# Transformer block: windowed grouped-query attention, then a SiLU feed-forward with dequantised weights

A Trainium2 kernel in raw Bass, and a series of changes to it. Each change is traced through the code, then its result is given.

Attention runs as 32 steps, two 512-token halves for each of eight KV heads in two sequences. The Tensor engine projects, scores, transposes and multiplies in PSUM bank pairs; the Scalar engine rounds results to high parts and takes exponentials; the Vector engine forms low parts, softmax statistics and residual sums; Pool splits weights and normalises probabilities. Beside the attention steps, Pool and the Vector engine dequantise the feed-forward weights in 256-column chunks through the two slots of `nf_line`, and SP stores them to DRAM. The feed-forward then runs over seven pairs of weight tiles. Counting semaphores with closed-form thresholds (`times`, `of_pair`) order all engines and protect every reused slot and bank.

## The inputs

The reference program's inputs, by name, type and shape:

~~~text
L0_attn_x: float32 [2, 1024, 512]
L0_attn_wq: float32 [4096, 512]
L0_attn_wk: float32 [1024, 512]
L0_attn_wv: float32 [1024, 512]
L0_attn_wo: float32 [512, 4096]
L0_ffn_gate_q: int32 [1792, 512]
L0_ffn_gate_absmax: float32 [14336]
L0_ffn_up_q: int32 [1792, 512]
L0_ffn_up_absmax: float32 [14336]
L0_ffn_down_q: int32 [512, 1792]
L0_ffn_down_absmax: float32 [14336]
~~~

## The kernel

This version passes the check below. Parts that the changes do not touch are left out, as marked.

~~~python
from contextlib import ExitStack
import concourse.bass as bass
import concourse.mybir as mybir
import numpy as np
F32 = mybir.dt.float32
F32R = mybir.dt.float32r
I32 = mybir.dt.int32
ALU = mybir.AluOpType
ACT = mybir.ActivationFunctionType
AX = mybir.AxisListType
P = 128
BATCH, SEQ, D = 2, 1024, 512
N_KV, GROUP, HD, WINDOW = 8, 4, 128, 64
M_FFN, QBLOCK = 1792, 64
EPS = 1e-5
SCALE = float(HD) ** -0.5
MASKED = -1.0e30
KC = D // P
STEP = 512
TILES = BATCH * SEQ // P
SEQ_TILES = SEQ // P
ITS = BATCH * N_KV
STEPS = 2 * ITS
BLOCKS = STEP // QBLOCK
BANKS = BLOCKS // 2
MT = M_FFN // P
PAIRS = MT // 2
CH = 256
NF_CHUNKS = 3 * D // CH
NF_PER_STEP = NF_CHUNKS // 2
NF_ITS = MT
V_AT, K_AT, Q_AT = 0, KC * HD, 2 * KC * HD
QKV_COLS = Q_AT + KC * GROUP * HD
WO_COLS = GROUP * D
NF_LINES = [
# ... lines 36 to 44 left out
def times(i, c, per, off):
    const = c * per + off
    assert const >= 0
    return const if i is None else i * (2 * per) + const
def of_pair(i, p, per, off):
    return per * p + off if i is None else i * per + (per * p + off)
def build(nc, x, w_qkv, w_o, codes, absmax, out):
    ctx = ExitStack()
    with ctx:
        w_ffn = nc.dram_tensor("w_ffn_dram", (MT, P, 3 * D), F32).ap()
        sems = {}
        def sem(name):
            if name not in sems:
                sems[name] = ctx.enter_context(nc.semaphore(name))
            return sems[name]
        def sb(stack, name, shape, dt=F32):
            return stack.enter_context(nc.sbuf_tensor(name, shape, dt))
# ... lines 62 to 77 left out
        with ExitStack() as att:
# ... lines 79 to 84 left out
            qT = sb(att, "qT", [P, GROUP // 2, BLOCKS, 2, QBLOCK])
            kT = sb(att, "kT", [P, 2, WINDOW + STEP])
            vT = sb(att, "vT", [P, 2, WINDOW + STEP])
            vwin_hi = sb(att, "vwin_hi", [P, BLOCKS, HD], F32R)
            vwin_lo = sb(att, "vwin_lo", [P, BLOCKS, HD], F32R)
            masked_s = sb(att, "masked_s", [P, 2, 4, P])
            probs = sb(att, "probs", [P, 2, 4, P])
            pT_hi = sb(att, "pT_hi", [P, 2, 2, 2 * P], F32R)
            pT_lo = sb(att, "pT_lo", [P, 2, 2, 2 * P], F32R)
            oT_hi = sb(att, "oT_hi", [P, GROUP, STEP], F32R)
            oT_lo = sb(att, "oT_lo", [P, GROUP, STEP], F32R)
            mask = sb(att, "mask", [P, 2, P])
            rowmax = sb(att, "rowmax", [P, 2, 4])
            negmax = sb(att, "negmax", [P, 2, 4])
            rowsum = sb(att, "rowsum", [P, 2, 4])
            rsum = sb(att, "rsum", [P, 2, 4])
        with ExitStack() as ffn:
            x2T = [[sb(ffn, f"x2T{b}_{part}", [P, KC, SEQ], F32R) for part in ("hi", "lo")]
                   for b in range(BATCH)]
            hT_hi = sb(ffn, "hT_hi", [P, 2, TILES * P], F32R)
            hT_lo = sb(ffn, "hT_lo", [P, 2, TILES * P], F32R)
            silu_g = sb(ffn, "silu_g", [P, 2, STEP])
            h_full = sb(ffn, "h_full", [P, 2, STEP])
        def bank_pair(name):
            return [ctx.enter_context(nc.psum_tensor(f"{name}{k}", [P, STEP], F32)) for k in range(2)]
        ps_r, ps_s, ps_p, ps_o = (bank_pair(n) for n in ("ps_r", "ps_s", "ps_p", "ps_o"))
        def o_slot(oT, j):
            return oT[:, :, 2 * QBLOCK * j:2 * QBLOCK * (j + 1)].rearrange("p h (b q) -> p b h q", b=2)
        def o_psum(j):
            return ps_o[j % 2][:].rearrange("p (b h q) -> p b h q", b=2, h=GROUP)
        block = ctx.enter_context(nc.Block())
        @block.sync
        def _(sp):
            def load_x(t0, t1):
                sp.dma_start(resid[:, t0:t1, :],
                             x[P * t0:P * t1, :].rearrange("(t p) d -> p t d", p=P)
                             ).then_inc(sem(f"x_loaded{t0}"), 16)
            def load_qkv(i, it, g):
                sp.wait_ge(sem("wo_split"), times(i, 2 * it, 2, 0))
                sp.dma_start(w_raw[:], w_qkv[g]).then_inc(sem("raw_loaded"), 16)
            def load_wo(i, it, g):
                sp.wait_ge(sem("qkv_split"), times(i, 2 * it, 3, 6))
                sp.dma_start(w_raw[:, 0:WO_COLS], w_o[g]).then_inc(sem("raw_loaded"), 16)
            def nf_place(i, it, m):
                col = m * CH
                return (bass.ds(it if i is None else i + it, 1), slice(col, col + CH))
            def nf_load(i, it, m):
# ... lines 132 to 138 left out
                for half in range(2):
                    sp.dma_start(nf_am[64 * half:64 * half + 64, m % 2, :],
                                 absmax[tile, half, cols].broadcast_to([64, CH])).then_inc(loaded, 16)
            def nf_store(i, it, m):
                tile, cols = nf_place(i, it, m)
                sp.wait_ge(sem("nf_dequantised"), times(i, 2 * it, NF_PER_STEP, m + 1))
                sp.dma_start(w_ffn[tile, :, cols].rearrange("o p c -> (o p) c"),
                             nf_line[:, m % 2, 0, :]).then_inc(sem(f"nf_stored{m % 2}"), 16)
            def iteration(i, it, g, next_g, nf):
                if nf:
                    nf_load(i, it, 0)
                    if i is not None or it:
                        nf_store(i, it - 1, NF_CHUNKS - 1)
                load_wo(i, it, g)
                for m in range(1, NF_CHUNKS) if nf else ():
                    nf_load(i, it, m)
                    if m == NF_CHUNKS - 1 and next_g is not None:
                        load_qkv(i, it + 1, next_g)
                    nf_store(i, it, m - 1)
                if not nf and next_g is not None:
                    load_qkv(i, it + 1, next_g)
# ... lines 160 to 188 left out
        def _(pool):
            pool.memset(ident[:], 0.0).then_inc(sem("ident_zero"), 1)
            pool.wait_ge(sem("ident_zero"), 1)
            pool.affine_select(out=ident[:], in_=ident[:], compare_op=ALU.not_equal, fill=1.0, base=0,
# ... lines 193 to 211 left out
            def waits_end():
                pool.sem_inc(sem("pool_waits"), 1)
            def split_qkv(i, it, at, to):
                last = QKV_COLS // 512
                if i is None and it == 0:
                    pool.wait_ge(sem("raw_loaded" if at else "first_vk_loaded"), 16)
                elif at == 0:
                    pool.wait_ge(sem("raw_loaded"), times(i, 2 * it, 16, 16))
                    if i is not None or it > 0:
                        pool.wait_ge(sem("proj_ready"), times(i, 2 * it, 6, 0))
                for k in range(at, to):
                    cols = slice(512 * k, 512 * k + 512)
                    if k == at:
                        waits_end()
                    pool.tensor_scalar(qkv_hi[:, cols], w_raw[:, cols], 1.0, 0.0, ALU.mult, ALU.add
                                       ).then_inc(sem("qkv_rounded"), 1)
                    pool.wait_ge(sem("qkv_rounded"), times(i, 2 * it, last // 2, k + 1))
                    pool.tensor_tensor(qkv_lo[:, cols], w_raw[:, cols], qkv_hi[:, cols].bitcast(F32),
                                       ALU.subtract).then_inc(sem("qkv_split"), 1)
# ... lines 231 to 242 left out
            def nf_lines(i, it, m):
                q = nf_q[:, m % 2, :]
                pool.wait_ge(sem(f"nf_loaded{m % 2}"), times(i, 2 * it, 72, 48 * (m // 2 + 1)))
                if i is not None or it or m >= 2:
                    pool.wait_ge(sem(f"nf_stored{m % 2}"), times(i, 2 * it, 24, 16 * (m // 2)))
                waits_end()
                L = [nf_line[:, m % 2, j, :] for j in range(8)]
                pool.tensor_scalar(L[3], q, 1.0, -7.0, ALU.mult, ALU.add).then_inc(sem("nf_shifted"), 1)
                pool.tensor_scalar(L[7], q, 1.0, -8.0, ALU.mult, ALU.add).then_inc(sem("nf_shifted"), 1)
                pool.wait_ge(sem("nf_shifted"), times(i, 2 * it, NF_CHUNKS, 2 * (m + 1)))
                waits_end()
                for j in (0, 1, 2, 4, 5, 6):
                    shift, slope, intercept = NF_LINES[j]
                    last = pool.tensor_scalar(L[j], {0: q, 7: L[3], 8: L[7]}[shift], slope, intercept,
                                              ALU.mult, ALU.add)
                last.then_inc(sem("nf_six_lines"), 1)
                pool.wait_ge(sem("nf_six_lines"), times(i, 2 * it, NF_PER_STEP, m + 1))
                waits_end()
                for j in (3, 7):
                    _, slope, intercept = NF_LINES[j]
                    last = pool.tensor_scalar(L[j], L[j], slope, intercept, ALU.mult, ALU.add)
                last.then_inc(sem("nf_lines_done"), 1)
            def normalise(i, c, j):
                pool.wait_ge(sem("rsum_ready"), times(i, c, 4, j + 1))
                p = probs[:, j % 2]
                pool.tensor_tensor(p, p, rsum[:, j % 2, :, None].broadcast_to([P, 4, P]),
                                   ALU.mult).then_inc(sem("normalised"), 1)
            def iteration(i, it, nf, next_nf, last=False):
                c = 2 * it
                for m in range(1, NF_PER_STEP) if nf else ():
                    nf_lines(i, it, m)
                for j in range(BANKS):
                    normalise(i, c, j)
                if nf:
                    nf_lines(i, it, NF_PER_STEP)
                split_wo(i, it)
                for m in range(NF_PER_STEP + 1, NF_CHUNKS) if nf else ():
                    nf_lines(i, it, m)
                if not last:
                    split_qkv(i, it + 1, 0, 2)
                for j in range(BANKS):
                    normalise(i, c + 1, j)
                    if not last:
                        split_qkv(i, it + 1, j + 2, j + 3)
                if next_nf:
                    nf_lines(i, it + 1, 0)
            split_qkv(None, 0, 0, 2)
            split_qkv(None, 0, 2, QKV_COLS // 512)
            nf_lines(None, 0, 0)
            iteration(None, 0, True, True)
# ... lines 293 to 297 left out
            def split_wf(i, off, kinds, name):
                n = 2 * len(kinds)
                waits_end()
                for a, (t, m) in enumerate((t, m) for t in range(2) for m in kinds):
                    raw = wf_raw[:, t, m, :]
                    pool.tensor_scalar(wf_hi[:, t, m, :], raw, 1.0, 0.0, ALU.mult, ALU.add
                                       ).then_inc(sem(name + "_rounded"), 1)
                    pool.wait_ge(sem(name + "_rounded"), (off * n + a + 1) if i is None else i * n + (off * n + a + 1))
                    pool.tensor_tensor(wf_lo[:, t, m, :], raw, wf_hi[:, t, m, :].bitcast(F32),
                                       ALU.subtract).then_inc(sem(name + "_split"), 1)
            def wf_down(i, off):
                split_wf(i, off, (2,), "down")
            def round_h(i, off):
                for n in range(8):
                    tb, t = n // 2, n % 2
                    pool.wait_ge(sem("h_ready"), (8 * off + n + 1) if i is None else i * 8 + (8 * off + n + 1))
                    waits_end()
                    pool.tensor_scalar(hT_hi[:, t, STEP * tb:STEP * tb + STEP], h_full[:, t, :],
                                       1.0, None, ALU.mult).then_inc(sem("h_rounded"), 1)
# ... lines 317 to 319 left out
            with pool.Fori(0, PAIRS - 1) as i:
# ... lines 321 to 323 left out
                split_wf(i, 1, (0, 1), "gateup")
                pool.wait_ge(sem("down_ready"), i * TILES + TILES)
                wf_down(i, 1)
            round_h(None, PAIRS - 1)
        @block.scalar
        def _(act):
            def copy(out_, in_):
                return act.activation(out_, in_, ACT.Copy)
            def stds(t0, t1, n):
                act.wait_ge(sem("var_ready"), n)
                act.wait_ge(sem("eps_ready"), 1)
                act.activation(std[:, t0:t1], meanvar[:, t0:t1, 1], ACT.Sqrt, bias=eps[:, 0:1]
                               ).then_inc(sem("std_ready"), 1)
            def norm_hi(n, hi, ps, at):
                act.wait_ge(sem("xnT_ready"), n + 1)
                copy(hi[:, :, at * P:at * P + P],
                     ps[n % 2][:].rearrange("p (k t) -> p k t", k=KC)).then_inc(sem("xnT_rounded"), 1)
            def norm1_hi(t):
                norm_hi(t, xnT_hi, ps_s, t % SEQ_TILES)
            def norm2_hi(t):
                norm_hi(TILES + t, x2T[t // SEQ_TILES][0], ps_s if t < 4 else ps_r, t % SEQ_TILES)
            def step(i, c, first=False, extra={}):
                u = c % 2
                def point(name):
                    for f, t in extra.get(name, ()):
                        f(t)
                act.wait_ge(sem("proj_ready"), times(i, c, 6, 1))
                if not first:
                    act.wait_ge(sem("vwin_ready"), times(i, c, 2, 0))
                else:
                    act.wait_ge(sem("pad_zero"), 1)
                ps = ps_r[0]
                if u == 0:
                    copy(vT[:, 1, 0:WINDOW], ps[:, STEP - WINDOW:STEP])
                copy(vT[:, u, WINDOW:], ps[:]).then_inc(sem("v_copied"), 1)
                act.wait_ge(sem("proj_ready"), times(i, c, 6, 2))
                if not first:
                    act.wait_ge(sem("score_ready"), times(i, c, 4, 0))
                ps = ps_r[1]
                if u == 0:
# ... lines 364 to 366 left out
                for h in range(GROUP):
                    act.wait_ge(sem("proj_ready"), times(i, c, 6, 3 + h))
                    copy(qT[:, h // 2, :, h % 2, :], ps_r[h % 2][:].rearrange(
                        "p (b q) -> p b q", b=BLOCKS)).then_inc(sem("qk_copied"), 1)
                    k = h
                    if k >= 2:
                        continue
                    act.wait_ge(sem("vwin_ready"), times(i, c, 2, k + 1))
                    if not first:
                        act.wait_ge(sem("pv_ready"), times(i, c, 4, 0))
                    copy(vwin_hi[:, 4 * k:4 * k + 4, :], ps_p[k][:].rearrange("p (w d) -> p w d", w=4)
                         ).then_inc(sem("vwin_rounded"), 1)
                    point(f"query{h}")
                def exps(j):
                    act.wait_ge(sem("negmax_ready"), times(i, c, 4, j + 1))
                    if not first or j >= 2:
                        act.wait_ge(sem("pT_ready"), times(i, c, 4, j - 1))
                    for t in range(4):
                        last = act.activation(probs[:, j % 2, t, :], masked_s[:, j % 2, t, :], ACT.Exp,
                                              bias=negmax[:, j % 2, t:t + 1], scale=SCALE,
                                              accum_out=rowsum[:, j % 2, t:t + 1])
                    last.then_inc(sem("exp_done"), 1)
                def pT(j):
                    act.wait_ge(sem("pT_ready"), times(i, c, 4, j + 1))
                    if not first or j >= 2:
                        act.wait_ge(sem("pv_ready"), times(i, c, 4, j - 1))
                    copy(pT_hi[:, j % 2], ps_p[j % 2][:].rearrange("p (b q) -> p b q", b=2)
                         ).then_inc(sem("pT_rounded"), 1)
                def oT(j):
                    act.wait_ge(sem("pv_ready"), times(i, c, 4, j + 1))
                    if not first:
                        act.wait_ge(sem("out_ready"), times(i, c - 1, 4, j + 1))
                    copy(o_slot(oT_hi, j), o_psum(j)).then_inc(sem("oT_rounded"), 1)
                exps(0)
                exps(1)
                pT(0)
                exps(2)
                pT(1)
                exps(3)
                oT(0)
                pT(2)
                oT(1)
                point("out3")
# ... lines 410 to 414 left out
            def boundary(t):
                return {"out3": [(norm1_hi, t)], "values2": [(norm1_hi, t + 1)],
                        "values3": [(norm1_hi, t + 2), (norm1_hi, t + 3)]}, second_half(t)
            def second_half(t):
                return {"keys": [(norm1_hi, t + 4), (norm1_hi, t + 5)],
                        "query0": [(norm1_hi, t + 6), (norm1_hi, t + 7)]}
            stds(0, 4, 4)
            for t in range(4):
                norm1_hi(t)
            stds(4, SEQ_TILES, SEQ_TILES)
            step(None, 0, True, second_half(0))
            stds(SEQ_TILES, TILES, TILES)
            step(None, 1)
            with act.Fori(0, N_KV - 2) as i:
                step(i, 2)
                step(i, 3)
            step(None, 2 * N_KV - 2)
            before, after = boundary(SEQ_TILES)
            step(None, 2 * N_KV - 1, extra=before)
            step(None, 2 * N_KV, extra=after)
            step(None, 2 * N_KV + 1)
            with act.Fori(0, NF_ITS - N_KV - 1) as i:
                step(i, 2 * N_KV + 2)
                step(i, 2 * N_KV + 3)
            stds(0, SEQ_TILES, TILES + SEQ_TILES)
            for c in range(2 * NF_ITS, STEPS - 1):
                step(None, c)
            step(None, STEPS - 1, extra={"values2": [(norm2_hi, 0)], "values3": [(norm2_hi, 1)]})
            stds(SEQ_TILES, SEQ_TILES + 4, TILES + SEQ_TILES + 4)
            norm2_hi(2)
            norm2_hi(3)
            def silu(i, p, n):
                act.wait_ge(sem("gate_ready"), of_pair(i, p, 8, n + 1))
                if n >= 2:
                    act.wait_ge(sem("h_ready"), of_pair(i, p, 8, n - 1))
                act.activation(silu_g[:, n % 2, :], ps_s[n % 2][:], ACT.Silu
                               ).then_inc(sem("silu_ready"), 1)
# ... lines 452 to 467 left out
        def _(dve):
            def variances(t, n):
                dve.bn_stats(stats[:, t, :], resid[:, t, :]).then_inc(sem("stats_ready"), 1)
                dve.wait_ge(sem("stats_ready"), n + 1)
                dve.bn_aggr(meanvar[:, t, :], stats[:, t, :]).then_inc(sem("var_ready"), 1)
            def rstds(t0, t1, n):
                dve.wait_ge(sem("std_ready"), n)
                dve.reciprocal(rstd[:, t0:t1], std[:, t0:t1]).then_inc(sem("rstd_ready"), 1)
            def normalise(t, n, r):
                dve.wait_ge(sem("rstd_ready"), r)
                if n >= 2:
                    dve.wait_ge(sem("xnT_ready"), n - 1)
                dve.tensor_scalar(xn[:, n % 2, :], resid[:, t, :], meanvar[:, t, 0:1], rstd[:, t:t + 1],
                                  ALU.subtract, ALU.mult).then_inc(sem("xn_ready"), 1)
            def norm_lo(n, lo, hi, ps, at):
                dve.wait_ge(sem("xnT_rounded"), n + 1)
                cols = slice(at * P, at * P + P)
                dve.tensor_tensor(lo[:, :, cols], ps[n % 2][:].rearrange("p (k t) -> p k t", k=KC),
                                  hi[:, :, cols].bitcast(F32), ALU.subtract
                                  ).then_inc(sem("xnT_split"), 1)
            def normalise1(t):
                normalise(t, t, min(t // 4, 2) + 1)
            def norm1_lo(t):
                norm_lo(t, xnT_lo, xnT_hi, ps_s, t % SEQ_TILES)
            def normalise2(t):
                normalise(t, TILES + t, 3 + max(t // 4, 1))
            def norm2_lo(t):
                hi, lo = x2T[t // SEQ_TILES]
                norm_lo(TILES + t, lo, hi, ps_s if t < 4 else ps_r, t % SEQ_TILES)
            def rest(lo, ps, hi):
                return dve.tensor_tensor(lo, ps, hi.bitcast(F32), ALU.subtract)
            def nf_least(i, it, m):
                L = [nf_line[:, m % 2, j, :] for j in range(8)]
                dve.wait_ge(sem("nf_lines_done"), times(i, 2 * it, NF_PER_STEP, m + 1))
                dve.scalar_tensor_tensor(L[0], L[0], 0.0, L[1], ALU.min, ALU.min)
                dve.tensor_tensor(L[2], L[2], L[3], ALU.min)
                dve.scalar_tensor_tensor(L[4], L[4], 0.0, L[5], ALU.max, ALU.max)
                dve.tensor_tensor(L[6], L[6], L[7], ALU.max).then_inc(sem("nf_quarters"), 1)
            def nf_combine(i, it, m):
                L = [nf_line[:, m % 2, j, :] for j in range(8)]
# ... lines 508 to 515 left out
            def step(i, c, nf, first=False, extra={}):
                u = c % 2
                def point(name):
                    for f, t in extra.get(name, ()):
                        f(t)
                def vwin(k):
                    dve.wait_ge(sem("vwin_rounded"), times(i, c, 2, k + 1))
                    w = slice(4 * k, 4 * k + 4)
                    rest(vwin_lo[:, w, :], ps_p[k][:].rearrange("p (w d) -> p w d", w=4),
                         vwin_hi[:, w, :]).then_inc(sem("vwin_split"), 1)
                def softmax(j):
                    dve.wait_ge(sem("score_ready"), times(i, c, 4, j + 1))
                    if not first or j >= 2:
                        dve.wait_ge(sem("exp_done"), times(i, c, 4, j - 1))
                    m = mask[:, 0:2] if u == 0 and j == 0 else mask[:, 1:2].broadcast_to([P, 2, P])
                    s = masked_s[:, j % 2]
                    dve.tensor_tensor(s.rearrange("p (b g) k -> p b g k", b=2),
                                      ps_s[j % 2][:].rearrange("p (b g k) -> p b g k", b=2, g=2),
                                      m[:, :, None, :].broadcast_to([P, 2, 2, P]),
                                      ALU.add).then_inc(sem("masked"), 1)
                    dve.wait_ge(sem("masked"), times(i, c, 4, j + 1))
                    dve.tensor_reduce(rowmax[:, j % 2, :], s, AX.X, ALU.max).then_inc(sem("max_ready"), 1)
                    dve.wait_ge(sem("max_ready"), times(i, c, 4, j + 1))
                    dve.tensor_scalar(negmax[:, j % 2, :], rowmax[:, j % 2, :], -SCALE, None, ALU.mult
                                      ).then_inc(sem("negmax_ready"), 1)
                def recip(j):
                    dve.wait_ge(sem("exp_done"), times(i, c, 4, j + 1))
                    if not first or j >= 2:
                        dve.wait_ge(sem("normalised"), times(i, c, 4, j - 1))
                    dve.reciprocal(rsum[:, j % 2, :], rowsum[:, j % 2, :]).then_inc(sem("rsum_ready"), 1)
                def pT(j):
                    dve.wait_ge(sem("pT_rounded"), times(i, c, 4, j + 1))
                    rest(pT_lo[:, j % 2], ps_p[j % 2][:].rearrange("p (b q) -> p b q", b=2), pT_hi[:, j % 2]
                         ).then_inc(sem("pT_split"), 1)
                def oT(j):
                    dve.wait_ge(sem("oT_rounded"), times(i, c, 4, j + 1))
                    rest(o_slot(oT_lo, j), o_psum(j), o_slot(oT_hi, j)).then_inc(sem("oT_split"), 1)
                def add_out(k):
                    if not first:
                        residual(i, c, k)
                def nf_part(k):
                    if nf:
                        (nf_combine if k % 2 else nf_least)(i, c // 2, u * NF_PER_STEP + k // 2)
                point("start")
                nf_part(0)
                nf_part(1)
                vwin(0)
                vwin(1)
                nf_part(2)
                nf_part(3)
                nf_part(4)
                softmax(0)
                softmax(1)
                add_out(0)
                recip(0)
                softmax(2)
                recip(1)
                softmax(3)
                add_out(1)
                pT(0)
                nf_part(5)
                recip(2)
                pT(1)
                add_out(2)
                recip(3)
                oT(0)
                pT(2)
                oT(1)
                add_out(3)
                point("out3")
                pT(3)
                oT(2)
                point("values2")
                oT(3)
                point("values3")
            def residual(i, c, k):
                dve.wait_ge(sem("out_ready"), times(i, c - 1, 4, k + 1))
                u = (c - 1) % 2
                seq = 0 if c - 1 < STEPS // 2 else SEQ_TILES
                r = resid[:, seq + 4 * u + k, :]
                dve.tensor_tensor(r, ps_r[k % 2][:], r, ALU.add).then_inc(sem("out_added"), 1)
            def second_half(t):
                return {"start": [(norm1_lo, t + 4), (norm1_lo, t + 5), (normalise1, t + 6),
                                  (normalise1, t + 7), (norm1_lo, t + 6), (norm1_lo, t + 7)]}
            dve.memset(eps[:], EPS).then_inc(sem("eps_ready"), 1)
            for t in range(4):
                dve.wait_ge(sem(f"x_loaded{t}"), 16)
                variances(t, t)
# ... lines 604 to 609 left out
            dve.wait_ge(sem("x_loaded4"), 16)
            for t in range(4, SEQ_TILES):
                variances(t, t)
            rstds(4, SEQ_TILES, 2)
            normalise1(4)
            normalise1(5)
            step(None, 0, True, True, second_half(0))
            dve.wait_ge(sem("x_loaded8"), 16)
            for t in range(SEQ_TILES, TILES):
                variances(t, t)
            step(None, 1, True)
            rstds(SEQ_TILES, TILES, 3)
            with dve.Fori(0, N_KV - 2) as i:
                step(i, 2, True)
                step(i, 3, True)
            step(None, 2 * N_KV - 2, True)
            t = SEQ_TILES
            step(None, 2 * N_KV - 1, True, extra={
                "start": [(normalise1, t), (normalise1, t + 1)],
                "out3": [(norm1_lo, t), (normalise1, t + 2)],
                "values2": [(norm1_lo, t + 1), (normalise1, t + 3)],
                "values3": [(norm1_lo, t + 2), (norm1_lo, t + 3), (normalise1, t + 4), (normalise1, t + 5)]})
            step(None, 2 * N_KV, True, extra=second_half(t))
            step(None, 2 * N_KV + 1, True)
            with dve.Fori(0, NF_ITS - N_KV - 1) as i:
                step(i, 2 * N_KV + 2, True)
                step(i, 2 * N_KV + 3, True)
            dve.wait_ge(sem("out_added"), 4 * STEPS // 2)
            for t in range(SEQ_TILES):
                variances(t, TILES + t)
            step(None, 2 * NF_ITS, False)
            rstds(0, SEQ_TILES, 4)
            for c in range(2 * NF_ITS + 1, STEPS - 1):
                step(None, c, False)
            step(None, STEPS - 1, False, extra={
                "start": [(normalise2, 0), (normalise2, 1)],
                "values2": [(norm2_lo, 0), (normalise2, 2)],
                "values3": [(norm2_lo, 1), (normalise2, 3)]})
            def second_variances(t0, count):
                dve.wait_ge(sem("out_added"), count)
                for t in range(t0, t0 + 4):
                    variances(t, TILES + t)
# ... lines 652 to 662 left out
            def inner(i, p, n):
                dve.wait_ge(sem("up_ready"), of_pair(i, p, 8, n + 1))
                dve.wait_ge(sem("silu_ready"), of_pair(i, p, 8, n + 1))
                if n >= 2:
                    dve.wait_ge(sem("h_split"), of_pair(i, p, 8, n - 1))
                dve.tensor_tensor(h_full[:, n % 2, :], ps_p[n % 2][:], silu_g[:, n % 2, :], ALU.mult
                                  ).then_inc(sem("h_ready"), 1)
            def inner_lo(i, p, n):
                cols = slice(STEP * (n // 2), STEP * (n // 2) + STEP)
                dve.wait_ge(sem("h_rounded"), of_pair(i, p, 8, n + 1))
                dve.tensor_tensor(hT_lo[:, n % 2, cols], h_full[:, n % 2, :],
                                  hT_hi[:, n % 2, cols].bitcast(F32), ALU.subtract
                                  ).then_inc(sem("h_split"), 1)
            def down(i, p):
                for t in range(TILES):
                    dve.wait_ge(sem("down_ready"), of_pair(i, p, TILES, t + 1))
                    r = resid[:, t, :]
                    dve.tensor_tensor(r, ps_o[t % 2][:], r, ALU.add).then_inc(sem("down_added"), 1)
            for tb in range(4):
                t = 4 * tb + 4
                if tb < 3:
# ... lines 684 to 693 left out
                if tb == 1:
                    rstds(12, 16, 6)
                if tb < 2:
                    normalise2(t + 4)
                    normalise2(t + 5)
                inner(None, 0, 2 * tb + 1)
                inner_lo(None, 0, 2 * tb + 1)
            down(None, 0)
            with dve.Fori(0, PAIRS - 1) as i:
                for n in range(8):
                    inner(i, 1, n)
                    if n:
                        inner_lo(i, 1, n - 1)
                inner_lo(i, 1, 7)
                down(i, 1)
        @block.tensor
        def _(pe):
            def product(ps, parts):
                n = 3 * len(parts)
                a = 0
                for (s_hi, s_lo), (m_hi, m_lo) in parts:
                    for s, m in ((s_hi, m_hi), (s_hi, m_lo), (s_lo, m_hi)):
                        last = pe.matmul(ps, s, m, start=(a == 0), stop=(a == n - 1))
                        a += 1
                return last
            def transposes(n, ps):
                pe.wait_ge(sem("xn_ready"), n + 1)
                if n >= 2:
                    pe.wait_ge(sem("xnT_split"), n - 1)
                for k in range(KC):
                    last = pe.transpose(ps[n % 2][:, k * P:k * P + P], xn[:, n % 2, k * P:k * P + P], ident[:])
                last.then_inc(sem("xnT_ready"), 1)
            def tile1(t):
                if t in (SEQ_TILES, SEQ_TILES + 1):
                    pe.wait_ge(sem("masked"), 4 * STEPS // 2 - 1 + t % 2)
                transposes(t, ps_s)
            def tile2(t):
                if t < 2:
                    pe.wait_ge(sem("masked"), 4 * STEPS - 1 + t)
                transposes(TILES + t, ps_s if t < 4 else ps_r)
            def project(i, c, at, width, cols, bank):
                toks = slice(STEP * (c % 2), STEP * (c % 2) + STEP)
                def part(w, k):
                    a = at + k * width + cols
                    return w[:, a:a + HD]
                product(ps_r[bank][:], [
                    ((part(qkv_hi, k), part(qkv_lo, k)), (xnT_hi[:, k, toks], xnT_lo[:, k, toks]))
                    for k in range(KC)]).then_inc(sem("proj_ready"), 1)
            def values_of(i, c):
                if c % 2 == 0:
                    pe.wait_ge(sem("qkv_split"), times(i, c, 3, 1))
                if i is not None or c >= 2:
                    pe.wait_ge(sem("out_added"), times(i, c - 2, 4, 3))
                project(i, c, V_AT, HD, 0, 0)
            def keys_of(i, c):
                if i is not None or c >= 2:
                    pe.wait_ge(sem("out_added"), times(i, c - 2, 4, 4))
                if c % 2 == 0:
                    pe.wait_ge(sem("qkv_split"), times(i, c, 3, 2))
                project(i, c, K_AT, HD, 0, 1)
            def step(i, c, first=False, ahead=True, extra={}):
                u = c % 2
                def point(name):
                    for f, t in extra.get(name, ()):
                        f(t)
                def windows(k):
                    if not first:
                        pe.wait_ge(sem("pT_split"), times(i, c, 4, k - 1))
                    for w in range(4):
                        b = 4 * k + w
                        last = pe.transpose(ps_p[k][:, w * HD:w * HD + HD],
                                            vT[:, u, QBLOCK * b:QBLOCK * b + 2 * WINDOW], ident[:])
                    last.then_inc(sem("vwin_ready"), 1)
                point("keys")
                for h in range(GROUP):
# ... lines 769 to 778 left out
                def scores(j, g):
                    if g == 0 and (not first or j >= 2):
                        pe.wait_ge(sem("masked"), times(i, c, 4, j - 1))
                    if g == 0 and j < 2 and i is None and c % (2 * N_KV) == 0:
                        pe.wait_ge(sem("xnT_split"), SEQ_TILES * (c // (2 * N_KV) + 1))
                    for b in range(2):
                        keys = slice(QBLOCK * (2 * j + b), QBLOCK * (2 * j + b) + 2 * WINDOW)
                        at = (2 * b + g) * P
                        last = pe.matmul(ps_s[j % 2][:, at:at + P],
                                         qT[:, g, 2 * j + b].rearrange("p h q -> p (h q)"),
                                         kT[:, u, keys], start=True, stop=True)
                    if g == 1:
                        last.then_inc(sem("score_ready"), 1)
                def probs_T(j):
                    pe.wait_ge(sem("normalised"), times(i, c, 4, j + 1))
                    if j >= 2:
                        pe.wait_ge(sem("pT_split"), times(i, c, 4, j - 1))
                    else:
                        pe.wait_ge(sem("vwin_split"), times(i, c, 2, j + 1))
                    for t in range(4):
                        last = pe.transpose(ps_p[j % 2][:, t * P:t * P + P], probs[:, j % 2, t, :], ident[:])
                    last.then_inc(sem("pT_ready"), 1)
                def values(j):
                    pe.wait_ge(sem("pT_split"), times(i, c, 4, j + 1))
                    pe.wait_ge(sem("vwin_split"), times(i, c, 2, j // 2 + 1))
                    if not first or j >= 2:
                        pe.wait_ge(sem("oT_split"), times(i, c, 4, j - 1))
                    for b in range(2):
                        last = product(ps_o[j % 2][:, b * 2 * P:(b + 1) * 2 * P], [
                            ((vwin_hi[:, 2 * j + b, :], vwin_lo[:, 2 * j + b, :]),
                             (pT_hi[:, j % 2, b, :], pT_lo[:, j % 2, b, :]))])
                    last.then_inc(sem("pv_ready"), 1)
                def out_tile(k):
                    if not first:
                        outputs(i, c, k)
# ... lines 814 to 819 left out
                out_tile(0)
                scores(2, 0)
                scores(2, 1)
                scores(3, 0)
                scores(3, 1)
                out_tile(1)
                probs_T(0)
                probs_T(1)
                out_tile(2)
                values(0)
                probs_T(2)
                values(1)
                out_tile(3)
                point("out3")
                probs_T(3)
                values(2)
                point("values2")
                if ahead:
                    values_of(i, c + 1)
                values(3)
                point("values3")
                if ahead:
                    keys_of(i, c + 1)
            def outputs(i, c, k):
                pe.wait_ge(sem("oT_split"), times(i, c - 1, 4, k + 1))
                if k == 0:
                    pe.wait_ge(sem("wo_split"), times(i, (c - 1) // 2 * 2, 2, 4))
                if k < 2:
                    if c < STEPS:
                        pe.wait_ge(sem("qk_copied"), times(i, c, 5, 4 + k))
                    else:
                        pe.wait_ge(sem("out_added"), times(i, c - 2, 4, 3 + k))
                else:
                    pe.wait_ge(sem("out_added"), times(i, c - 1, 4, k - 1))
                t = slice(k * P, k * P + P)
                product(ps_r[k % 2][:], [((oT_hi[:, h, t], oT_lo[:, h, t]), (wo_hi[:, h, :], wo_lo[:, h, :]))
                                         for h in range(GROUP)]).then_inc(sem("out_ready"), 1)
            def second_half(t):
                return {"keys": [(tile1, t + 4), (tile1, t + 5)], "query0": [(tile1, t + 6), (tile1, t + 7)]}
            def first_values_keys(c, tiles):
                pe.wait_ge(sem("xnT_split"), tiles)
                values_of(None, c)
                keys_of(None, c)
# ... lines 863 to 890 left out
            def gate_up(i, p, tb, t, m):
                n = 2 * tb + t
                toks = slice(STEP * (tb % 2), STEP * (tb % 2) + STEP)
                x_hi, x_lo = x2T[tb // 2]
                ps, ready, free = ((ps_s, "gate_ready", "silu_ready"), (ps_p, "up_ready", "h_ready"))[m]
                if n >= 2:
                    pe.wait_ge(sem(free), of_pair(i, p, 8, n - 1))
                product(ps[n % 2][:], [
                    ((wf_hi[:, t, m, k * P:k * P + P], wf_lo[:, t, m, k * P:k * P + P]),
                     (x_hi[:, k, toks], x_lo[:, k, toks])) for k in range(KC)]).then_inc(sem(ready), 1)
            def down(i, p):
                pe.wait_ge(sem("down_split"), of_pair(i, p, 2, 2))
                for t in range(TILES):
                    pe.wait_ge(sem("h_split"), of_pair(i, p, 8, 2 * (t // 4) + 2))
                    if t >= 2:
                        pe.wait_ge(sem("down_added"), of_pair(i, p, TILES, t - 1))
                    tt = slice(t * P, t * P + P)
                    product(ps_o[t % 2][:], [
                        ((hT_hi[:, a, tt], hT_lo[:, a, tt]), (wf_hi[:, a, 2, :], wf_lo[:, a, 2, :]))
                        for a in range(2)]).then_inc(sem("down_ready"), 1)
            pe.wait_ge(sem("gateup_split"), 4)
            for tb in range(4):
                pe.wait_ge(sem("xnT_split"), TILES + 4 * tb + 4)
                for t in range(2):
                    for m in range(2):
                        if tb < 3 and (t, m) != (0, 0):
                            for k in {(0, 1): (4,), (1, 0): (5,), (1, 1): (6, 7)}[t, m]:
                                if tb == 0 and k < 6:
                                    pe.wait_ge(sem("out_added"), 4 * STEPS - 1 + k % 2)
                                tile2(4 * tb + k)
                        gate_up(None, 0, tb, t, m)
# ... lines 922 to 929 left out
def group(i, off):
    return i + off
def kernel(**inputs):
    import concourse.bacc as bacc
    from concourse.bass_utils import run_bass_kernel_spmd
    def by_chunk(w, rows, cols):
        return w.reshape(rows // P, P, cols).transpose(1, 0, 2).reshape(P, -1)
# ... lines 937 to 957 left out
    args = [nc.dram_tensor(k, v.shape, mybir.dt.from_np(v.dtype), kind="ExternalInput").ap()
            for k, v in arrays.items()]
    out = nc.dram_tensor("out_dram", (BATCH * SEQ, D), F32, kind="ExternalOutput").ap()
# ... lines 961 to 964 left out
~~~

## The check

Each version is built for the chip and then run in the instruction-level simulator with its race detector on. The run must end, and the outputs must be finite and agree with the reference within bounds. A version can fail by a data race (a PSUM bank conflict among them), a semaphore race, a deadlock, NaN or inf, wrong values, a read of memory that it has not written, or a refusal by the build. The simulator fills memory that was never written with NaN and refuses most reads of bytes that still belong to an earlier tile.

## Change 1, to the kernel above

~~~diff
--- before.py
+++ after.py
@@ -553,17 +553,15 @@
                 def add_out(k):
                     if not first:
                         residual(i, c, k)
-                def nf_part(k):
-                    if nf:
+                def nf_parts(*parts):
+                    for k in parts if nf else ():
                         (nf_combine if k % 2 else nf_least)(i, c // 2, u * NF_PER_STEP + k // 2)
                 point("start")
-                nf_part(0)
-                nf_part(1)
+                nf_parts(*(() if first else (0, 1)))
                 vwin(0)
                 vwin(1)
-                nf_part(2)
-                nf_part(3)
-                nf_part(4)
+                point("windows")
+                nf_parts(*((0, 1) if first else (2, 3, 4)))
                 softmax(0)
                 softmax(1)
                 add_out(0)
@@ -571,11 +569,11 @@
                 softmax(2)
                 recip(1)
                 softmax(3)
+                recip(2)
                 add_out(1)
                 pT(0)
-                nf_part(5)
-                recip(2)
                 pT(1)
+                nf_parts(*((2, 3) if first else (5,)))
                 add_out(2)
                 recip(3)
                 oT(0)
@@ -587,6 +585,7 @@
                 oT(2)
                 point("values2")
                 oT(3)
+                nf_parts(*((4, 5) if first else ()))
                 point("values3")
             def residual(i, c, k):
                 dve.wait_ge(sem("out_ready"), times(i, c - 1, 4, k + 1))
~~~

The change reorders the Vector engine's step: the first step's dequantisation parts come later, other steps' part 5 follows `pT(1)`, and `recip(2)` precedes `add_out(1)` and `pT(0)`. Two things are to be checked: whether `recip(2)`'s `exp_done` wait can be met before `pT(0)` runs, and whether each first-step `nf_combine` comes early enough for the `nf_stored` waits in Pool's `nf_lines`.

`recip(2)` waits for `exp_done` 4c+3 and `normalised` 4c+1. The third `exp_done` of a step comes from `exps(2)`, behind the Scalar engine's own `pT(0)`. Those two wait for `pT_ready` 4c+1, `negmax_ready` 4c+3 and, after the first step, `pv_ready` 4c-1 of the step before. `softmax(2)`, `recip(0)` and `vwin(0)` precede `recip(2)` on the Vector engine, so `probs_T(0)` gets its counts; `out_tile(1)` ahead of it waits for `qk_copied`, not for `add_out(1)`. The path never needs the Vector engine's `pT(0)`.

In iteration 0 `nf_lines` waits for `nf_stored0` 16 at chunk 2, `nf_stored1` 16 at chunk 3 and `nf_stored0` 32 at chunk 4. Parts 0 and 1 finish chunk 0 ahead of `softmax(0)`, before the step needs a `normalise`. Parts 2 and 3 precede `recip(3)`, and Pool reaches chunk 3 only after `normalise` 3, which needs that reciprocal. Chunk 4 follows; part 4 needs `nf_lines_done` 3, raised before the first `normalise`, so parts 4 and 5 are free to run.

Verdict: it passes the check.

Result: the version passed the check.

## Change 2, to the kernel above

~~~diff
--- before.py
+++ after.py
@@ -823,6 +823,9 @@
                 scores(3, 0)
                 scores(3, 1)
                 out_tile(1)
+                if first:
+                    values_of(i, c + 1)
+                    keys_of(i, c + 1)
                 probs_T(0)
                 probs_T(1)
                 out_tile(2)
@@ -834,11 +837,11 @@
                 probs_T(3)
                 values(2)
                 point("values2")
-                if ahead:
+                if ahead and not first:
                     values_of(i, c + 1)
                 values(3)
                 point("values3")
-                if ahead:
+                if ahead and not first:
                     keys_of(i, c + 1)
             def outputs(i, c, k):
                 pe.wait_ge(sem("oT_split"), times(i, c - 1, 4, k + 1))
~~~

In the first step the Tensor engine now issues the next step's `values_of` and `keys_of` before `probs_T(0)` instead of near the step's end. Two things are to be checked: whether the Scalar engine's query copies out of both `ps_r` banks are awaited before these projections overwrite them, and whether `xnT_hi` and `xnT_lo` for tiles 4 to 7 are known complete when they are read.

Ahead of the new calls the Tensor engine issues `scores(2, 1)`, which reads `qT[:, 1]`, the output of the Scalar engine's copies for h = 2 and h = 3. Those copies are the first step's last reads of `ps_r[0]` and `ps_r[1]`, since `outputs` and `residual` are skipped under `first`. The kernel above passes the race detector with that read, so both copies are finished before it. The Trainium skill's TensorE page states that matmuls start and complete in program order, so the projections write afterwards. For c = 1 they add no wait, and they raise `proj_ready` to 7 and 8, the counts that step 1 awaits.

`project` for c = 1 reads columns 512 to 1023, which are tiles 4 to 7. On the Vector engine `norm1_lo(7)` stands in `start`, ahead of `softmax(0)`; it waits for `xnT_rounded` 8, which covers `xnT_hi`, and raises `xnT_split` to 8. `scores` with j < 2 awaits that 8 when c = 0, and `scores(2, 0)` awaits `masked` 1 from `softmax(0)`. Both halves are complete when read.

Verdict: it passes the check.

Result: the version passed the check.

## Change 3, on top of change 1

~~~diff
--- before.py
+++ after.py
@@ -423,12 +423,12 @@
                 norm1_hi(t)
             stds(4, SEQ_TILES, SEQ_TILES)
             step(None, 0, True, second_half(0))
-            stds(SEQ_TILES, TILES, TILES)
             step(None, 1)
             with act.Fori(0, N_KV - 2) as i:
                 step(i, 2)
                 step(i, 3)
             step(None, 2 * N_KV - 2)
+            stds(SEQ_TILES, TILES, TILES)
             before, after = boundary(SEQ_TILES)
             step(None, 2 * N_KV - 1, extra=before)
             step(None, 2 * N_KV, extra=after)
@@ -436,9 +436,10 @@
             with act.Fori(0, NF_ITS - N_KV - 1) as i:
                 step(i, 2 * N_KV + 2)
                 step(i, 2 * N_KV + 3)
+            step(None, 2 * NF_ITS)
+            step(None, 2 * NF_ITS + 1)
             stds(0, SEQ_TILES, TILES + SEQ_TILES)
-            for c in range(2 * NF_ITS, STEPS - 1):
-                step(None, c)
+            step(None, STEPS - 2)
             step(None, STEPS - 1, extra={"values2": [(norm2_hi, 0)], "values3": [(norm2_hi, 1)]})
             stds(SEQ_TILES, SEQ_TILES + 4, TILES + SEQ_TILES + 4)
             norm2_hi(2)
@@ -560,7 +561,6 @@
                 nf_parts(*(() if first else (0, 1)))
                 vwin(0)
                 vwin(1)
-                point("windows")
                 nf_parts(*((0, 1) if first else (2, 3, 4)))
                 softmax(0)
                 softmax(1)
@@ -593,6 +593,8 @@
                 seq = 0 if c - 1 < STEPS // 2 else SEQ_TILES
                 r = resid[:, seq + 4 * u + k, :]
                 dve.tensor_tensor(r, ps_r[k % 2][:], r, ALU.add).then_inc(sem("out_added"), 1)
+            def variances_of(t0, t1, before):
+                return [(lambda t: variances(t, before + t), t) for t in range(t0, t1)]
             def second_half(t):
                 return {"start": [(norm1_lo, t + 4), (norm1_lo, t + 5), (normalise1, t + 6),
                                   (normalise1, t + 7), (norm1_lo, t + 6), (norm1_lo, t + 7)]}
@@ -614,14 +616,13 @@
             normalise1(5)
             step(None, 0, True, True, second_half(0))
             dve.wait_ge(sem("x_loaded8"), 16)
-            for t in range(SEQ_TILES, TILES):
-                variances(t, t)
-            step(None, 1, True)
-            rstds(SEQ_TILES, TILES, 3)
+            step(None, 1, True, extra={"start": variances_of(8, 10, 0), "out3": variances_of(10, 12, 0)})
             with dve.Fori(0, N_KV - 2) as i:
                 step(i, 2, True)
                 step(i, 3, True)
-            step(None, 2 * N_KV - 2, True)
+            step(None, 2 * N_KV - 2, True,
+                 extra={"start": variances_of(12, 14, 0), "out3": variances_of(14, 16, 0)})
+            rstds(SEQ_TILES, TILES, 3)
             t = SEQ_TILES
             step(None, 2 * N_KV - 1, True, extra={
                 "start": [(normalise1, t), (normalise1, t + 1)],
@@ -634,12 +635,10 @@
                 step(i, 2 * N_KV + 2, True)
                 step(i, 2 * N_KV + 3, True)
             dve.wait_ge(sem("out_added"), 4 * STEPS // 2)
-            for t in range(SEQ_TILES):
-                variances(t, TILES + t)
-            step(None, 2 * NF_ITS, False)
+            step(None, 2 * NF_ITS, False, extra={"start": variances_of(0, 4, TILES)})
+            step(None, 2 * NF_ITS + 1, False, extra={"start": variances_of(4, 8, TILES)})
+            step(None, STEPS - 2, False)
             rstds(0, SEQ_TILES, 4)
-            for c in range(2 * NF_ITS + 1, STEPS - 1):
-                step(None, c, False)
             step(None, STEPS - 1, False, extra={
                 "start": [(normalise2, 0), (normalise2, 1)],
                 "values2": [(norm2_lo, 0), (normalise2, 2)],
@@ -672,8 +671,8 @@
                 dve.tensor_tensor(hT_lo[:, n % 2, cols], h_full[:, n % 2, :],
                                   hT_hi[:, n % 2, cols].bitcast(F32), ALU.subtract
                                   ).then_inc(sem("h_split"), 1)
-            def down(i, p):
-                for t in range(TILES):
+            def down(i, p, t0, t1):
+                for t in range(t0, t1):
                     dve.wait_ge(sem("down_ready"), of_pair(i, p, TILES, t + 1))
                     r = resid[:, t, :]
                     dve.tensor_tensor(r, ps_o[t % 2][:], r, ALU.add).then_inc(sem("down_added"), 1)
@@ -696,15 +695,18 @@
                     normalise2(t + 4)
                     normalise2(t + 5)
                 inner(None, 0, 2 * tb + 1)
+                if tb == 3:
+                    down(None, 0, 0, 1)
                 inner_lo(None, 0, 2 * tb + 1)
-            down(None, 0)
+            down(None, 0, 1, TILES)
             with dve.Fori(0, PAIRS - 1) as i:
                 for n in range(8):
                     inner(i, 1, n)
                     if n:
                         inner_lo(i, 1, n - 1)
+                down(i, 1, 0, 1)
                 inner_lo(i, 1, 7)
-                down(i, 1)
+                down(i, 1, 1, TILES)
         @block.tensor
         def _(pe):
             def product(ps, parts):
@@ -822,6 +824,9 @@
                 scores(3, 0)
                 scores(3, 1)
                 out_tile(1)
+                if first:
+                    values_of(i, c + 1)
+                    keys_of(i, c + 1)
                 probs_T(0)
                 probs_T(1)
                 out_tile(2)
@@ -833,11 +838,11 @@
                 probs_T(3)
                 values(2)
                 point("values2")
-                if ahead:
+                if ahead and not first:
                     values_of(i, c + 1)
                 values(3)
                 point("values3")
-                if ahead:
+                if ahead and not first:
                     keys_of(i, c + 1)
             def outputs(i, c, k):
                 pe.wait_ge(sem("oT_split"), times(i, c - 1, 4, k + 1))
~~~

The change spreads `variances` over several steps, moves `stds` and `rstds` to match, advances the first step's next projections, and puts FFN `down` tile 0 before the last `inner_lo`. Two things are to be checked: whether `down_ready` for tile 0 can arrive before the last `h_split` increment, and whether `var_ready` and `std_ready` reach each awaited count only with the intended tiles finished.

For tile 0 the Tensor engine's `down` waits for `down_split` 2p+2 and `h_split` 8p+2, because `2 * (t // 4) + 2` is 2; only tiles 12 to 15 need 8p+8. `inner` 7, just ahead on the Vector engine, has already awaited `h_split` 8p+6 and `up_ready` 8p+8, so every gate and up product is done. On Pool `split_wf` waits only for its own rounding, a later pair's `wf_down` also follows a wait for the previous pair's `down_ready`, which the Vector engine's earlier `down` has already awaited, and `round_h` waits for `h_ready`, which `inner` 7 completes. Tile 0 therefore arrives without the last `inner_lo`.

`variances` counts in tile order: 8 before step 0, 12 in step 1, 16 at `out3` of step 14. The Scalar engine's `stds` awaits 16 after its step 14 and gives `std_ready` 3, which `rstds` awaits after the Vector engine's step 14. The second pass, behind `out_added` 64, reaches 20 in step 28 and 24 in step 29; `stds` awaits 24 after step 29, and `rstds` awaits `std_ready` 4 after step 30. The early projections follow `scores(2, 1)`, which reads the last query copies, and `masked` 1, raised after `norm1_lo(7)`.

Verdict: it passes the check.

Result: the version passed the check.

## Change 4, on top of change 3

~~~diff
--- before.py
+++ after.py
@@ -88,7 +88,7 @@
             vwin_hi = sb(att, "vwin_hi", [P, BLOCKS, HD], F32R)
             vwin_lo = sb(att, "vwin_lo", [P, BLOCKS, HD], F32R)
             masked_s = sb(att, "masked_s", [P, 2, 4, P])
-            probs = sb(att, "probs", [P, 2, 4, P])
+            probs = sb(att, "probs", [P, BANKS, 4, P])
             pT_hi = sb(att, "pT_hi", [P, 2, 2, 2 * P], F32R)
             pT_lo = sb(att, "pT_lo", [P, 2, 2, 2 * P], F32R)
             oT_hi = sb(att, "oT_hi", [P, GROUP, STEP], F32R)
@@ -96,8 +96,8 @@
             mask = sb(att, "mask", [P, 2, P])
             rowmax = sb(att, "rowmax", [P, 2, 4])
             negmax = sb(att, "negmax", [P, 2, 4])
-            rowsum = sb(att, "rowsum", [P, 2, 4])
-            rsum = sb(att, "rsum", [P, 2, 4])
+            rowsum = sb(att, "rowsum", [P, BANKS, 4])
+            rsum = sb(att, "rsum", [P, BANKS, 4])
         with ExitStack() as ffn:
             x2T = [[sb(ffn, f"x2T{b}_{part}", [P, KC, SEQ], F32R) for part in ("hi", "lo")]
                    for b in range(BATCH)]
@@ -264,8 +264,8 @@
                 last.then_inc(sem("nf_lines_done"), 1)
             def normalise(i, c, j):
                 pool.wait_ge(sem("rsum_ready"), times(i, c, 4, j + 1))
-                p = probs[:, j % 2]
-                pool.tensor_tensor(p, p, rsum[:, j % 2, :, None].broadcast_to([P, 4, P]),
+                p = probs[:, j]
+                pool.tensor_tensor(p, p, rsum[:, j, :, None].broadcast_to([P, 4, P]),
                                    ALU.mult).then_inc(sem("normalised"), 1)
             def iteration(i, it, nf, next_nf, last=False):
                 c = 2 * it
@@ -282,8 +282,8 @@
                     split_qkv(i, it + 1, 0, 2)
                 for j in range(BANKS):
                     normalise(i, c + 1, j)
-                    if not last:
-                        split_qkv(i, it + 1, j + 2, j + 3)
+                    if not last and j:
+                        split_qkv(i, it + 1, (2, 4, 5)[j - 1], (4, 5, 6)[j - 1])
                 if next_nf:
                     nf_lines(i, it + 1, 0)
             split_qkv(None, 0, 0, 2)
@@ -379,12 +379,12 @@
                     point(f"query{h}")
                 def exps(j):
                     act.wait_ge(sem("negmax_ready"), times(i, c, 4, j + 1))
-                    if not first or j >= 2:
-                        act.wait_ge(sem("pT_ready"), times(i, c, 4, j - 1))
+                    if not first:
+                        act.wait_ge(sem("pT_ready"), times(i, c, 4, 0))
                     for t in range(4):
-                        last = act.activation(probs[:, j % 2, t, :], masked_s[:, j % 2, t, :], ACT.Exp,
+                        last = act.activation(probs[:, j, t, :], masked_s[:, j % 2, t, :], ACT.Exp,
                                               bias=negmax[:, j % 2, t:t + 1], scale=SCALE,
-                                              accum_out=rowsum[:, j % 2, t:t + 1])
+                                              accum_out=rowsum[:, j, t:t + 1])
                     last.then_inc(sem("exp_done"), 1)
                 def pT(j):
                     act.wait_ge(sem("pT_ready"), times(i, c, 4, j + 1))
@@ -399,8 +399,8 @@
                     copy(o_slot(oT_hi, j), o_psum(j)).then_inc(sem("oT_rounded"), 1)
                 exps(0)
                 exps(1)
+                exps(2)
                 pT(0)
-                exps(2)
                 pT(1)
                 exps(3)
                 oT(0)
@@ -541,9 +541,9 @@
                                       ).then_inc(sem("negmax_ready"), 1)
                 def recip(j):
                     dve.wait_ge(sem("exp_done"), times(i, c, 4, j + 1))
-                    if not first or j >= 2:
-                        dve.wait_ge(sem("normalised"), times(i, c, 4, j - 1))
-                    dve.reciprocal(rsum[:, j % 2, :], rowsum[:, j % 2, :]).then_inc(sem("rsum_ready"), 1)
+                    if not first:
+                        dve.wait_ge(sem("normalised"), times(i, c, 4, 0))
+                    dve.reciprocal(rsum[:, j, :], rowsum[:, j, :]).then_inc(sem("rsum_ready"), 1)
                 def pT(j):
                     dve.wait_ge(sem("pT_rounded"), times(i, c, 4, j + 1))
                     rest(pT_lo[:, j % 2], ps_p[j % 2][:].rearrange("p (b q) -> p b q", b=2), pT_hi[:, j % 2]
@@ -561,6 +561,7 @@
                 nf_parts(*(() if first else (0, 1)))
                 vwin(0)
                 vwin(1)
+                point("windows")
                 nf_parts(*((0, 1) if first else (2, 3, 4)))
                 softmax(0)
                 softmax(1)
@@ -614,14 +615,14 @@
             rstds(4, SEQ_TILES, 2)
             normalise1(4)
             normalise1(5)
-            step(None, 0, True, True, second_half(0))
             dve.wait_ge(sem("x_loaded8"), 16)
-            step(None, 1, True, extra={"start": variances_of(8, 10, 0), "out3": variances_of(10, 12, 0)})
+            step(None, 0, True, True, {**second_half(0), "out3": variances_of(8, 12, 0)})
+            step(None, 1, True)
             with dve.Fori(0, N_KV - 2) as i:
                 step(i, 2, True)
                 step(i, 3, True)
             step(None, 2 * N_KV - 2, True,
-                 extra={"start": variances_of(12, 14, 0), "out3": variances_of(14, 16, 0)})
+                 extra={"windows": variances_of(12, 14, 0), "out3": variances_of(14, 16, 0)})
             rstds(SEQ_TILES, TILES, 3)
             t = SEQ_TILES
             step(None, 2 * N_KV - 1, True, extra={
@@ -797,7 +798,7 @@
                     else:
                         pe.wait_ge(sem("vwin_split"), times(i, c, 2, j + 1))
                     for t in range(4):
-                        last = pe.transpose(ps_p[j % 2][:, t * P:t * P + P], probs[:, j % 2, t, :], ident[:])
+                        last = pe.transpose(ps_p[j % 2][:, t * P:t * P + P], probs[:, j, t, :], ident[:])
                     last.then_inc(sem("pT_ready"), 1)
                 def values(j):
                     pe.wait_ge(sem("pT_split"), times(i, c, 4, j + 1))
~~~

The change gives `probs`, `rowsum` and `rsum` one slot per bank, changes their waits, runs `exps(2)` before `pT(0)`, regroups `split_qkv`, and moves `variances`. Two things are to be checked: whether each slot's readers from the previous step have finished before `exps` and `recip` rewrite it, and whether the new `exps(2)` order and the earlier `x_loaded8` wait leave no cycle of waits.

`exps` now waits for `pT_ready` 4c, and each step raises it four times, so all four `probs` slots of step c-1 have been transposed. The last of those, `probs_T(3)`, awaited `normalised` 4c, and that `normalise` awaited `rsum_ready` 4c, so the reads of `rowsum` are finished too. `recip` waits for `normalised` 4c, after Pool's reads of every `rsum` slot. `masked_s` keeps two slots and `softmax` keeps its `exp_done` wait.

`exps(2)` needs `negmax_ready` 4c+3. `softmax(2)` stands ahead of the Vector engine's `pT(0)` and needs `exp_done` 4c+1; `add_out(0)` before it is fed by `out_tile(0)`, issued ahead of `scores(2, 0)`. The Scalar engine's `pT(0)` then needs `recip(0)`, which is earlier still. `load_x` is one `dma_start` without a wait. The version it starts from awaits `x_loaded8` before step 1, while SP's iteration 0 stores chunk 3, combined in step 1; so that load precedes the iteration and all its stores. Pool's ranges 0-2, 2-4, 4-5 and 5-6 split each `qkv` chunk once.

Verdict: it passes the check.

Result: the version passed the check.

## Change 5, on top of change 3

~~~diff
--- before.py
+++ after.py
@@ -88,7 +88,7 @@
             vwin_hi = sb(att, "vwin_hi", [P, BLOCKS, HD], F32R)
             vwin_lo = sb(att, "vwin_lo", [P, BLOCKS, HD], F32R)
             masked_s = sb(att, "masked_s", [P, 2, 4, P])
-            probs = sb(att, "probs", [P, 2, 4, P])
+            probs = sb(att, "probs", [P, BANKS, 4, P])
             pT_hi = sb(att, "pT_hi", [P, 2, 2, 2 * P], F32R)
             pT_lo = sb(att, "pT_lo", [P, 2, 2, 2 * P], F32R)
             oT_hi = sb(att, "oT_hi", [P, GROUP, STEP], F32R)
@@ -96,8 +96,8 @@
             mask = sb(att, "mask", [P, 2, P])
             rowmax = sb(att, "rowmax", [P, 2, 4])
             negmax = sb(att, "negmax", [P, 2, 4])
-            rowsum = sb(att, "rowsum", [P, 2, 4])
-            rsum = sb(att, "rsum", [P, 2, 4])
+            rowsum = sb(att, "rowsum", [P, BANKS, 4])
+            rsum = sb(att, "rsum", [P, BANKS, 4])
         with ExitStack() as ffn:
             x2T = [[sb(ffn, f"x2T{b}_{part}", [P, KC, SEQ], F32R) for part in ("hi", "lo")]
                    for b in range(BATCH)]
@@ -264,8 +264,8 @@
                 last.then_inc(sem("nf_lines_done"), 1)
             def normalise(i, c, j):
                 pool.wait_ge(sem("rsum_ready"), times(i, c, 4, j + 1))
-                p = probs[:, j % 2]
-                pool.tensor_tensor(p, p, rsum[:, j % 2, :, None].broadcast_to([P, 4, P]),
+                p = probs[:, j]
+                pool.tensor_tensor(p, p, rsum[:, j, :, None].broadcast_to([P, 4, P]),
                                    ALU.mult).then_inc(sem("normalised"), 1)
             def iteration(i, it, nf, next_nf, last=False):
                 c = 2 * it
@@ -282,8 +282,8 @@
                     split_qkv(i, it + 1, 0, 2)
                 for j in range(BANKS):
                     normalise(i, c + 1, j)
-                    if not last:
-                        split_qkv(i, it + 1, j + 2, j + 3)
+                    if not last and j:
+                        split_qkv(i, it + 1, (2, 4, 5)[j - 1], (4, 5, 6)[j - 1])
                 if next_nf:
                     nf_lines(i, it + 1, 0)
             split_qkv(None, 0, 0, 2)
@@ -379,12 +379,12 @@
                     point(f"query{h}")
                 def exps(j):
                     act.wait_ge(sem("negmax_ready"), times(i, c, 4, j + 1))
-                    if not first or j >= 2:
-                        act.wait_ge(sem("pT_ready"), times(i, c, 4, j - 1))
+                    if not first:
+                        act.wait_ge(sem("pT_ready"), times(i, c, 4, 0))
                     for t in range(4):
-                        last = act.activation(probs[:, j % 2, t, :], masked_s[:, j % 2, t, :], ACT.Exp,
+                        last = act.activation(probs[:, j, t, :], masked_s[:, j % 2, t, :], ACT.Exp,
                                               bias=negmax[:, j % 2, t:t + 1], scale=SCALE,
-                                              accum_out=rowsum[:, j % 2, t:t + 1])
+                                              accum_out=rowsum[:, j, t:t + 1])
                     last.then_inc(sem("exp_done"), 1)
                 def pT(j):
                     act.wait_ge(sem("pT_ready"), times(i, c, 4, j + 1))
@@ -399,8 +399,8 @@
                     copy(o_slot(oT_hi, j), o_psum(j)).then_inc(sem("oT_rounded"), 1)
                 exps(0)
                 exps(1)
+                exps(2)
                 pT(0)
-                exps(2)
                 pT(1)
                 exps(3)
                 oT(0)
@@ -541,9 +541,9 @@
                                       ).then_inc(sem("negmax_ready"), 1)
                 def recip(j):
                     dve.wait_ge(sem("exp_done"), times(i, c, 4, j + 1))
-                    if not first or j >= 2:
-                        dve.wait_ge(sem("normalised"), times(i, c, 4, j - 1))
-                    dve.reciprocal(rsum[:, j % 2, :], rowsum[:, j % 2, :]).then_inc(sem("rsum_ready"), 1)
+                    if not first:
+                        dve.wait_ge(sem("normalised"), times(i, c, 4, 0))
+                    dve.reciprocal(rsum[:, j, :], rowsum[:, j, :]).then_inc(sem("rsum_ready"), 1)
                 def pT(j):
                     dve.wait_ge(sem("pT_rounded"), times(i, c, 4, j + 1))
                     rest(pT_lo[:, j % 2], ps_p[j % 2][:].rearrange("p (b q) -> p b q", b=2), pT_hi[:, j % 2]
@@ -561,6 +561,7 @@
                 nf_parts(*(() if first else (0, 1)))
                 vwin(0)
                 vwin(1)
+                point("windows")
                 nf_parts(*((0, 1) if first else (2, 3, 4)))
                 softmax(0)
                 softmax(1)
@@ -573,7 +574,7 @@
                 add_out(1)
                 pT(0)
                 pT(1)
-                nf_parts(*((2, 3) if first else (5,)))
+                nf_parts(*((0, 1) if first else (5,)))
                 add_out(2)
                 recip(3)
                 oT(0)
@@ -585,7 +586,7 @@
                 oT(2)
                 point("values2")
                 oT(3)
-                nf_parts(*((4, 5) if first else ()))
+                nf_parts(*((2, 3, 4, 5) if first else ()))
                 point("values3")
             def residual(i, c, k):
                 dve.wait_ge(sem("out_ready"), times(i, c - 1, 4, k + 1))
@@ -614,14 +615,14 @@
             rstds(4, SEQ_TILES, 2)
             normalise1(4)
             normalise1(5)
-            step(None, 0, True, True, second_half(0))
             dve.wait_ge(sem("x_loaded8"), 16)
-            step(None, 1, True, extra={"start": variances_of(8, 10, 0), "out3": variances_of(10, 12, 0)})
+            step(None, 0, True, True, {**second_half(0), "windows": variances_of(8, 12, 0)})
+            step(None, 1, True)
             with dve.Fori(0, N_KV - 2) as i:
                 step(i, 2, True)
                 step(i, 3, True)
             step(None, 2 * N_KV - 2, True,
-                 extra={"start": variances_of(12, 14, 0), "out3": variances_of(14, 16, 0)})
+                 extra={"windows": variances_of(12, 14, 0), "out3": variances_of(14, 16, 0)})
             rstds(SEQ_TILES, TILES, 3)
             t = SEQ_TILES
             step(None, 2 * N_KV - 1, True, extra={
@@ -797,7 +798,7 @@
                     else:
                         pe.wait_ge(sem("vwin_split"), times(i, c, 2, j + 1))
                     for t in range(4):
-                        last = pe.transpose(ps_p[j % 2][:, t * P:t * P + P], probs[:, j % 2, t, :], ident[:])
+                        last = pe.transpose(ps_p[j % 2][:, t * P:t * P + P], probs[:, j, t, :], ident[:])
                     last.then_inc(sem("pT_ready"), 1)
                 def values(j):
                     pe.wait_ge(sem("pT_split"), times(i, c, 4, j + 1))
~~~

The change gives `probs`, `rowsum` and `rsum` one slot per bank with changed waits, regroups `split_qkv`, moves `variances`, and alters the first step's later `nf_parts` lists. Two things are to be checked: whether the previous step's readers of each slot finish before it is rewritten, and whether the first step's three `nf_parts` calls run `nf_least` and `nf_combine` exactly once per chunk.

`exps` waits for `pT_ready` 4c and `recip` for `normalised` 4c. Each count rises four times a step, so every transpose of `probs` and every Pool read of `rsum` in step c-1 is over. `probs_T(3)` awaited `normalised` 4c, which follows `rsum_ready` 4c, so the `rowsum` reads are over as well. The slots hold.

In the first step the three lists are (0, 1), (0, 1) and (2, 3, 4, 5). Chunk 0 thus gets `nf_least` and `nf_combine` twice with identical arguments, hence identical wait counts. The first `nf_least` raised `nf_quarters` to 1, which released the first `nf_combine`; the second call asks for the same count and passes at once. Its read of `L[0]` is ordered after the first `nf_least`, but not after the second one's in-place write of `L[0]`. The Trainium skill's VectorE page says the DRAIN does not make a same-engine read-after-write safe. This is a race on `nf_line`.

By then slot 0 holds chunk 2's lines, because `nf_lines` 2 precedes `normalise` 0 on Pool. They are reduced prematurely, which is a second fault.

Verdict: it fails with a data race.

Result: the version failed with a data race.

~~~text
RaceCondition: Single-core race (core 0)
READ(nf_line) without proper synchronization with prior op WRITE(nf_line) which is DVE instruction #71, but this READ is only synchronized with DVE instructions through #66.
Prior Instruction I-2774 : DVE TensorScalarPtr wait:S[nf_lines_done]>=1 out=[dt.float32@nf_line_set:[[4096, 128], [1, 256]]] in=[dt.float32@nf_line_set:[[4096, 128], [1, 256]], 0, dt.float32@nf_line_set+256:[[4096, 128], [1, 256]]] op0=AluOpType.min reverse0=False op1=AluOpType.min reverse1=False apply_transpose=False is_tensor_scalar_addr=False is_scalar_tensor_tensor=True is_tensor_tensor_scan=False negate_second_output=False 
[cut]
~~~
